# End phase reworked: the last two output blocks finish in PSUM, and their SBUF space joins the residual-input prefetch slots

A Trainium2 kernel in raw Bass, reviewed for correctness before it was run.

## The reference

~~~python
import numpy as np
import jax
import jax.numpy as jnp
def _softmax(x, axis=-1):
    return jax.nn.softmax(x, axis=axis)
def _gelu(x):
    return jax.nn.gelu(x, approximate=True)
def _silu(x):
    return jax.nn.silu(x)
def _sigmoid(x):
    return jax.nn.sigmoid(x)
def _layernorm(x, axis=-1, eps=1e-05):
    m = jnp.mean(x, axis=axis, keepdims=True)
    v = jnp.var(x, axis=axis, keepdims=True)
    return (x - m) / jnp.sqrt(v + eps)
def _scatter_add(tgt, idx, src, axis=0):
    return tgt.at[idx].add(src)
def _segment_sum(src, seg, n):
    return jax.ops.segment_sum(src, seg, n)
kernel_name = 'mk_adaln_ffn_d1_seqx_r4_644fcb'
def setup_inputs(seed: int=0):
    np.random.seed(seed)
    _w = jnp.asarray
    def _rec_inputs():
        import jax
        import jax.numpy as jnp
        _rk = jax.random.key(seed)
        x = -7.109e-05 + 0.9999 * jax.random.normal(jax.random.fold_in(_rk, 1), (128, 64, 512), jnp.float32)
        _lenS = 64 - jax.random.randint(jax.random.fold_in(_rk, 7), (128,), 0, max(1, 64 // 4) + 1, jnp.int32)
        _lenS2 = 64 - jax.random.randint(jax.random.fold_in(_rk, 8), (128,), 0, max(1, 64 // 4) + 1, jnp.int32)
        itok_B_1_198 = jax.random.randint(jax.random.fold_in(_rk, 11), (128,), 1, 199, jnp.int32)
        return (x, itok_B_1_198)
    x, itok_B_1_198 = _rec_inputs()
    def _L0_cond_setup():
        import jax, jax.numpy as jnp
        import numpy as np
        B, C, T = (128, 64, 512)
        S, D = (200, 64)
        key = jax.random.key(seed)
        k1, k2, k3 = jax.random.split(key, 3)
        x = jax.random.normal(k1, (B, C, T), dtype=jnp.float32)
        conditions = jax.random.randint(k2, (B,), 0, S, dtype=jnp.int64)
        weights = jax.random.normal(k3, (S, C, D), dtype=jnp.float32) / jnp.sqrt(jnp.float32(C))
        return {'x': x, 'conditions': conditions, 'weights': weights}
    _L0_cond_all = _L0_cond_setup()
    _L0_cond_in = {k: v for k, v in _L0_cond_all.items() if k in ('weights',)}
    del _L0_cond_all
    def _L0_ffn_setup():
        import jax, jax.numpy as jnp
        import numpy as np
        THRESHOLD = 0.05
        ACT_BITS = 4
        QMAX = 2 ** (ACT_BITS - 1) - 1
        EPS = 1e-08
        def ternarize(W, threshold):
            absW = jnp.abs(W)
            delta = threshold * jnp.max(absW)
            mask = absW > delta
            n = jnp.maximum(jnp.sum(mask), 1)
            alpha = jnp.sum(jnp.where(mask, absW, 0.0)) / n
            Wt = alpha * jnp.sign(W) * mask
            return W + jax.lax.stop_gradient(Wt - W)
        def ternary_linear(x, W, b, threshold=THRESHOLD):
            Wq = ternarize(W, threshold)
            return jnp.einsum('bsd,hd->bsh', x, Wq) + b
        def fp4_activation(x):
            scale = jnp.max(jnp.abs(x)) / QMAX + EPS
            q = jnp.clip(jnp.round(x / scale), -QMAX, QMAX) * scale
            return x + jax.lax.stop_gradient(q - x)
        key = jax.random.key(seed)
        k1, k2, k3, k4, k5 = jax.random.split(key, 5)
        B, S, D, H = (2, 1024, 512, 2048)
        x = jax.random.normal(k1, (B, S, D), dtype=jnp.float32)
        W1 = jax.random.normal(k2, (H, D), dtype=jnp.float32) * (1.0 / np.sqrt(D))
        b1 = jax.random.normal(k3, (H,), dtype=jnp.float32) * 0.02
        W2 = jax.random.normal(k4, (D, H), dtype=jnp.float32) * (1.0 / np.sqrt(H))
        b2 = jax.random.normal(k5, (D,), dtype=jnp.float32) * 0.02
        return {'x': x, 'W1': W1, 'b1': b1, 'W2': W2, 'b2': b2}
    _L0_ffn_all = _L0_ffn_setup()
    _L0_ffn_in = {k: v for k, v in _L0_ffn_all.items() if k in ('W1', 'b1', 'W2', 'b2')}
    del _L0_ffn_all
    return {'x': x, 'itok_B_1_198': itok_B_1_198, 'L0_cond_weights': _L0_cond_in['weights'], 'L0_ffn_W1': _L0_ffn_in['W1'], 'L0_ffn_b1': _L0_ffn_in['b1'], 'L0_ffn_W2': _L0_ffn_in['W2'], 'L0_ffn_b2': _L0_ffn_in['b2']}
def reference(x, itok_B_1_198, L0_cond_weights, L0_ffn_W1, L0_ffn_b1, L0_ffn_W2, L0_ffn_b2):
    import jax
    import jax.numpy as jnp
    def _L0_cond_ref(x, conditions, weights):
        import jax, jax.numpy as jnp
        import numpy as np
        B, C, T = (128, 64, 512)
        S, D = (200, 64)
        w = weights[conditions]
        return jnp.einsum('bct,bcd->bdt', x, w)
    def _L0_ffn_ref(x, W1, b1, W2, b2):
        import jax, jax.numpy as jnp
        import numpy as np
        THRESHOLD = 0.05
        ACT_BITS = 4
        QMAX = 2 ** (ACT_BITS - 1) - 1
        EPS = 1e-08
        def ternarize(W, threshold):
            absW = jnp.abs(W)
            delta = threshold * jnp.max(absW)
            mask = absW > delta
            n = jnp.maximum(jnp.sum(mask), 1)
            alpha = jnp.sum(jnp.where(mask, absW, 0.0)) / n
            Wt = alpha * jnp.sign(W) * mask
            return W + jax.lax.stop_gradient(Wt - W)
        def ternary_linear(x, W, b, threshold=THRESHOLD):
            Wq = ternarize(W, threshold)
            return jnp.einsum('bsd,hd->bsh', x, Wq) + b
        def fp4_activation(x):
            scale = jnp.max(jnp.abs(x)) / QMAX + EPS
            q = jnp.clip(jnp.round(x / scale), -QMAX, QMAX) * scale
            return x + jax.lax.stop_gradient(q - x)
        h = ternary_linear(x, W1, b1)
        h = jax.nn.gelu(h, approximate=False)
        y = ternary_linear(h, W2, b2)
        return fp4_activation(y)
    x = x + _L0_ffn_ref(_L0_cond_ref(x, itok_B_1_198, L0_cond_weights), L0_ffn_W1, L0_ffn_b1, L0_ffn_W2, L0_ffn_b2)
    return x
_drawn_inputs = setup_inputs
def setup_inputs(seed=0):
    import zlib
    import numpy as np
    out = dict(_drawn_inputs(seed))
    spreads = {}
    factors = {}
    for name, (base, spread) in spreads.items():
        noise = np.random.default_rng([zlib.crc32(name.encode()), seed]).standard_normal(out[name].shape)
        drawn = base * np.exp(spread * noise) if base else spread * noise
        out[name] = jnp.asarray(drawn.astype(out[name].dtype))
    for name, factor in factors.items():
        out[name] = (out[name] * factor).astype(out[name].dtype)
    return out
~~~

## The kernel before

This version passed the check below.

Parts that the change does not touch are left out, as marked.

~~~python
import concourse.bass as bass
from concourse import mybir
from concourse.alu_op_type import AluOpType as ALU
from contextlib import ExitStack
FP32 = mybir.dt.float32
FP16 = mybir.dt.float16
I32 = mybir.dt.int32
ACT = mybir.ActivationFunctionType
AX = mybir.AxisListType
RMAX = bass.bass_isa.ReduceOp.max
RADD = bass.bass_isa.ReduceOp.add
P = 128
def build(nc, x, cond, wcond, W1, b1, W2, b2, out):
    B, C, T = x.shape
    S = wcond.shape[0]
    H = W1.shape[0]
    ROWS = B * C
    R = 512
    NB = ROWS // R
    RT = R // P
    KT = T // P
    HT = H // P
    WCH = 4
    HC = HT // WCH
    THRESHOLD, QMAX, EPS = 0.05, 7.0, 1e-8
    TOP = float(2 ** 14)
    TINY = float(2.0 ** -100)
    EXPONENT = 0x7F800000
    MAGIC = 1.5 * 2 ** 23
    HB = 4
    BB = R // C
    HALF = BB // 2
    AHEAD = 6
    TURNS2 = {10: (0, 1), 11: (2, 3), 12: (4, 5), 13: (6, 7), 14: (8, 9), 15: (10, 11)}
    TURNED = sum(len(t) for t in TURNS2.values())
    DIRECT = 2
    x_v = x.rearrange("b c t -> (b c) t").rearrange("(n p) t -> p n t", p=P)
    x_cbt = x.rearrange("b c t -> c b t")
    out_v = out.rearrange("b c t -> (b c) t").rearrange("(n p) t -> p n t", p=P)
    w_rows = wcond.rearrange("s c d -> (s c) d")
    W1_v = W1.rearrange("(j p) t -> p j t", p=P)
    W2_v = W2.rearrange("(n p) h -> p n h", p=P)
    ctx = ExitStack()
    with ctx:
        def sb(name, shape, dt):
            return ctx.enter_context(nc.sbuf_tensor(name, shape, dt))
        def pb(name, shape, dt):
            return ctx.enter_context(nc.psum_tensor(name, shape, dt))
        def sem(name):
            return ctx.enter_context(nc.semaphore(name))
        NY = NB - 2
        y = sb("y", [P, NY, RT, T], FP32)
        yx = sb("yx", [P, RT, T], FP32)
        yc = sb("yc", [P, RT, T], FP32)
        wts = sb("wts", [P, 2 * KT * H + 2 * HT * R], FP16)
        T1T = wts[:, 0:KT * H].rearrange("p (k h) -> p k h", k=KT)
        T2T = wts[:, KT * H:2 * KT * H].rearrange("p (j n) -> p j n", j=HT)
        hsp = wts[:, 2 * KT * H:].rearrange("p (a j r) -> p a j r", a=2, j=HT)
        g = sb("g", [P, HB, R], FP32)
        xs = sb("xs", [P, BB, T], FP16)
        b2b = sb("b2b", [P, T], FP32)
        wg = sb("wg", [P, BB, C], FP32)
        ws = sb("ws", [P, 2, BB, C], FP16)
        condb = sb("condb", [P, B], I32)
        idx = sb("idx", [P, B], I32)
        ids = sb("ids", [P, BB], I32)
        ident = sb("ident", [P, P], FP16)
        ident2 = sb("ident2", [P, P], FP16)
        nident = sb("nident", [P, P], FP16)
        idf = sb("idf", [HT, HT], FP32)
        ones = sb("ones", [P, P], FP16)
        b1r = sb("b1r", [HT, P], FP32)
        b1t = sb("b1t", [P, HT], FP32)
        st = sb("st", [P, 128], FP32)
        ymax = sb("ymax", [P, NB * RT], FP32)
        PIECES = [(b, slice(m, m + 1)) for b in (0, 1) for m in (0, 1)] + [(b, slice(0, 2)) for b in range(2, NB)]
        def y_of(b):
            return y[:, b, :, :] if b < NY else (yx, yc)[b - NY][:, :, :]
        def y_piece(b, m):
            return y_of(b).rearrange("p (m n) t -> p m n t", m=2)[:, m, :, :]
        xd = yx[:, :, :]
        csp = yc[:, :, :].bitcast(FP16).rearrange("p r t -> p (r t)")\
            .rearrange("p (a k r) -> p a k r", a=2, k=KT)
        def f16(ap):
            return ap.bitcast(FP16).rearrange("p s r t -> p (s r t)")
        w1abs = y[:, 0:4, :, :].rearrange("p s r t -> p (s r) t")
        w1s = y[:, 4:8, :, :].rearrange("p s r t -> p (s r) t")
        w2s = y[:, 8:12, :, :].rearrange("p s r t -> p (s r t)").rearrange("p (n h) -> p n h", n=RT)
        pos1 = f16(y[:, 12:14, :, :]).rearrange("p (j t) -> p j t", j=HT)
        mask1 = hsp[:, 0, :, :]
        tern2 = f16(y[:, 0:2, :, :]).rearrange("p (n h) -> p n h", n=RT)
        neg2 = f16(y[:, 2:4, :, :]).rearrange("p (n h) -> p n h", n=RT)
        dump_v = y[:, 12, :, :].rearrange("p r t -> p (r t)")
        dump_a = y[:, 13, :, :].rearrange("p r t -> p (r t)")
        xdirect = [hsp[:, 1, 0:HT // 2, :].rearrange("p j r -> p (j r)").bitcast(FP32).rearrange("p (r t) -> p r t", r=RT),
                   y[:, 4, :, :]]
        wdirect = ws[:, :, :, :].rearrange("p a b d -> p (a b d)").bitcast(FP32)\
            .rearrange("p (r n) -> p r n", r=RT)
        cf = g[:, :, :]
        def place(ap):
            return ap.rearrange("p (m n t) -> p m n t", m=2, n=2)
        t1_rows = T1T.rearrange("p k h -> p (k h)").bitcast(FP32)
        rest = wts[:, KT * H:].bitcast(FP32)
        parts = rest.rearrange("p (w m n t) -> p w m n t", w=3, m=4, n=2)
        xtail = [place(t1_rows[:, 0:RT * T]), place(t1_rows[:, RT * T:]),
                 place(g[:, :, :].rearrange("p j r -> p (j r)")),
                 place(xs[:, :, :].rearrange("p b t -> p (b t)").bitcast(FP32))]
        xtail += [parts[:, w, 0:2, :, :] for w in range(3)]
        xtail += [parts[:, 0:2, 2, :, :], parts[:, 0:2, 3, :, :], parts[:, 2, 2:4, :, :]]
        XS = len(xtail)
        APART = (7, 8)
        idt = xs[:, 0, 0:2 * B].bitcast(I32)
        slots = iter(range(128))
        def stat(n=1):
            s = [next(slots) for _ in range(n)]
            return st[:, s[0]:s[0] + n]
        wm1, wm2 = stat(WCH), stat(WCH)
        mx1, mx1r = stat(2), stat(2)
        mx2, mx2r = stat(), stat()
        dl1, nd1, dl2, nd2 = stat(), stat(), stat(), stat()
        rs1, rs1s, rs1r = stat(WCH), stat(), stat()
        ts2 = stat(WCH)
        n1, n1c, sm1, alpha1, alpha1p = stat(), stat(), stat(), stat(), stat()
        sp2, sn2 = stat(RT), stat(RT)
        sp2s, sn2s = stat(), stat()
        rt2, rt2r = stat(2), stat(2)
        sm2 = stat()
        xw, xwr, bxw, pxw, rxw, sxw = (stat(2) for _ in range(6))
        cinv = stat(2)
        nn2, n2, n2c, alpha2 = stat(), stat(), stat(), stat()
        pm, ms, mr = stat(KT), stat(2), stat(2)
        bc, pc, rc, s_c = stat(), stat(), stat(), stat()
        bh, bh2, ph, rh, s_h = stat(), stat(), stat(), stat(), stat()
        ascale, yscale = stat(), stat()
        ym, ymr, qs, qi = stat(), stat(), stat(), stat()
        magp, magn, zero, first_gelu = stat(), stat(), stat(), stat()
        psH = pb("psH", [P, HB, R], FP32)
        psC = pb("psC", [P, KT, HALF * C], FP32)
        psY = pb("psY", [P, 2, T], FP32)
        psC0 = psH[:, 0:2, :].rearrange("p i (k r) -> p (i k) r", k=2)
        psL = [psY[:, 0, :], psY[:, 1, :]] + [psC[:, :, :].rearrange("p k r -> p (k r)")[:, i * T:(i + 1) * T]
                                              for i in range(2)]
        psN = [psC[:, :, :].rearrange("p k r -> p (k r)")[:, 0:T], psH[:, 2, :]]
        cond_loaded, b1_loaded, b2_loaded = sem("cond_loaded"), sem("b1_loaded"), sem("b2_loaded")
        w1_loaded = [sem(f"w1_loaded{c}") for c in range(WCH)]
        w2_loaded = [sem(f"w2_loaded{c}") for c in range(RT)]
        w_gathered = [sem("w_gathered0"), sem("w_gathered1")]
        pool_waited = sem("pool_waited")
        pool_step, consts_made, ids_made = sem("pool_step"), sem("consts_made"), sem("ids_made")
        b1_turned, zero_made = sem("b1_turned"), sem("zero_made")
        b1_ready = sem("b1_ready")
        w1abs_made = sem("w1abs_made")
        relu_summed = sem("relu_summed")
        max1_part, max1_all = sem("max1_part"), sem("max1_all")
        max2_part, max2_all = sem("max2_part"), sem("max2_all")
        sum1_part, sum1_all = sem("sum1_part"), sem("sum1_all")
        sum2_part, sum2_all = sem("sum2_part"), sem("sum2_all")
        delta1_ready = sem("delta1_ready")
        t1_made, t2_made = sem("t1_made"), sem("t2_made")
        diagonal_cleared = sem("diagonal_cleared")
        w_turned, w_stored = sem("w_turned"), sem("w_stored")
        n1_counted, n2_counted = sem("n1_counted"), sem("n2_counted")
        n_read = sem("n_read")
        xd_loaded, xdirect_loaded = sem("xd_loaded"), sem("xdirect_loaded")
        xw_part, xw_all, xscale_ready = sem("xw_part"), sem("xw_all"), sem("xscale_ready")
        xhi_made, x_split = sem("xhi_made"), sem("x_split")
        w2_summed = sem("w2_summed")
        c_made, c_copied = sem("c_made"), sem("c_copied")
        cmax_part, cmax_all = sem("cmax_part"), sem("cmax_all")
        cscale_ready, hscale_ready = sem("cscale_ready"), sem("hscale_ready")
        chi_made, c_split = sem("chi_made"), sem("c_split")
        h_summed, g_made, hhi_made, h_split = sem("h_summed"), sem("g_made"), sem("hhi_made"), sem("h_split")
        quarters_used = sem("quarters_used")
        y_summed, y_stored, y_maxed = sem("y_summed"), sem("y_stored"), sem("y_maxed")
        dve_step = sem("dve_step")
        ymax_part, ymax_all, q_ready = sem("ymax_part"), sem("ymax_all"), sem("q_ready")
        xt_loaded = [sem(f"xt_loaded{s}") for s in range(XS)]
        q_rounded, q_clipped, q_whole, o_made = sem("q_rounded"), sem("q_clipped"), sem("q_whole"), sem("o_made")
        o_stored = sem("o_stored")
        block = ctx.enter_context(nc.Block())
        @block.sync
        def _(sp):
            def load_direct(b):
                sp.dma_start(xdirect[b], x_v[:, b * RT:(b + 1) * RT, :]).then_inc(xdirect_loaded, 16)
            def load_half(n, first_batch):
                for a in range(2):
                    sp.dma_start(xd[a * C:(a + 1) * C, :, :], x_cbt[:, bass.ds(first_batch, HALF), :])\
                        .then_inc(xd_loaded, 16)
            sp.dma_start(condb[:, :], cond.rearrange("(a b) -> a b", a=1).to_broadcast([P, B])).then_inc(cond_loaded, 16)
            for c in range(WCH):
                sp.dma_start(w1s[:, c * HC:(c + 1) * HC, :], W1_v[:, c * HC:(c + 1) * HC, :]).then_inc(w1_loaded[c], 16)
            load_direct(0)
            sp.wait_ge(w_gathered[1], 16 * HALF)
            for n in range(RT):
                sp.dma_start(w2s[:, n, :], W2_v[:, n, :]).then_inc(w2_loaded[n], 16)
            load_half(0, DIRECT * BB)
            sp.wait_ge(t1_made, WCH)
            sp.wait_ge(w1abs_made, WCH)
            load_direct(1)
            with sp.Fori(1, 2 * (NB - DIRECT)) as n:
                sp.wait_ge(x_split, n)
                load_half(n, n * HALF + DIRECT * BB)
            def load_tail(b):
                for m in (slice(0, 1), slice(1, 2)) if b % XS in APART else (slice(0, 2),):
                    rows = slice(b * RT + 2 * m.start, b * RT + 2 * m.stop)
                    sp.dma_start(xtail[b % XS][:, m, :, :], x_v[:, rows, :].rearrange("p (m n) t -> p m n t", n=2))\
                        .then_inc(xt_loaded[b % XS], 16)
            sp.wait_ge(h_summed, NB * HT)
            sp.wait_ge(c_made, 2 * NB)
            for b in range(2):
                load_tail(b)
            sp.wait_ge(h_split, NB * HT)
            for b in range(2, 4):
                load_tail(b)
            sp.wait_ge(quarters_used, 2)
            for b in range(4, 7):
                load_tail(b)
            sp.wait_ge(quarters_used, 3)
            load_tail(7)
            sp.wait_ge(y_summed, NB * RT)
            for b in range(8, XS):
                load_tail(b)
            for n, (b, m) in enumerate(PIECES):
                sp.wait_ge(o_made, n + 1)
                sp.dma_start(out_v[:, b * RT + 2 * m.start:b * RT + 2 * m.stop, :],
                             y_of(b)[:, 2 * m.start:2 * m.stop, :]).then_inc(o_stored, 16)
                if m.stop == 2 and b + XS < NB:
                    load_tail(b + XS)
            sp.wait_ge(o_stored, 16 * len(PIECES))
        @block.gpsimd
        def _(pool):
            steps = [0]
            def link(ins):
                steps[0] += 1
                ins.then_inc(pool_step, 1)
                pool.wait_ge(pool_step, steps[0])
            nc.gpsimd.iota(idx[0:C, :], [[0, B]], base=0, channel_multiplier=1)
            link(nc.gpsimd.iota(idx[C:P, :], [[0, B]], base=0, channel_multiplier=1))
            pool.wait_ge(cond_loaded, 16)
            link(nc.gpsimd.tensor_scalar(idt, condb[:, :], 0.0, float(S), ALU.is_lt, ALU.mult))
            link(nc.gpsimd.tensor_tensor(idt, idt, condb[:, :], ALU.add))
# ... lines 242 to 244 left out
            def gather(b, columns, direct=False):
# ... lines 246 to 248 left out
                for j in range(BB):
                    side = slice(j % 2 * C, (j % 2 + 1) * C)
                    nc.gpsimd.indirect_dma_start(
                        out=wdirect[side, j // 2, side] if direct else wg[:, j, :], out_offset=None, in_=w_rows[:, :],
                        in_offset=bass.IndirectOffsetOnAxis(ap=ids[0:C if direct else P, j:j + 1],
                                                            axis=0)).then_inc(w_gathered[j // HALF], 16)
            pool.wait_ge(diagonal_cleared, 1)
            gather(0, idx[:, 0:BB], direct=True)
# ... lines 257 to 285 left out
            block_step(0, idx[:, 2 * BB:3 * BB])
            with pool.Fori(1, NB - 2) as i:
                pool.wait_ge(x_split, 2 * i)
                block_step(i, idx[:, bass.ds((i + 2) * BB, BB)])
            all_max_c(NB - 1)
            pool.wait_ge(ymax_part, 1)
            nc.gpsimd.partition_all_reduce(ymr, ym, P, RMAX).then_inc(ymax_all, 1)
        @block.tensor
        def _(pe):
            def condition(b, half, direct=False):
                if direct:
                    pe.wait_ge(xdirect_loaded, 16 * b + 16)
                    pe.wait_ge(w_gathered[half], 16 * HALF * (b + 1))
                else:
                    pe.wait_ge(x_split, 2 * (b - DIRECT) + half + 1)
                if not (direct and b == 0):
                    pe.wait_ge(c_copied, 2 * b + half)
                for k in range(KT):
                    tk = slice(k * P, (k + 1) * P)
                    if direct:
                        for j in range(RT // 2):
                            r = half * RT // 2 + j
                            o = (psC0 if b == 0 and half == 1 else psC)[:, k, j * P:(j + 1) * P]
                            last = nc.tensor.matmul(o, xdirect[b][:, r, tk], wdirect[:, r, :], start=True, stop=True)
                        continue
                    for j in range(HALF):
                        n = half * HALF + j
                        for a in range(2):
# ... lines 314 to 316 left out
            def first(b, j, wait_bank=True):
                if wait_bank:
                    pe.wait_ge(g_made, HT * b + j - HB + 1)
                for k in range(KT):
                    for a in range(2):
# ... lines 322 to 324 left out
            def second(b, r, wait_bank=True):
                if wait_bank:
                    pe.wait_ge(y_stored, RT * b + r - 1)
                for j in range(HT):
                    if r == 0:
                        pe.wait_ge(h_split, HT * b + j + 1)
                    for a in range(2):
                        last = nc.tensor.matmul(psY[:, r % 2, :], hsp[:, a, j, r * P:(r + 1) * P], T2T[:, j, :],
                                                start=(j == 0 and a == 0), stop=(j == HT - 1 and a == 1))
                last.then_inc(y_summed, 1)
            def count(bank, masks, ended, sem_ended, begun):
                for m in range(len(masks)):
                    last = nc.tensor.matmul(psN[bank], ones[:, :], masks[m], start=(begun and m == 0),
                                            stop=(ended and m == len(masks) - 1))
                if ended:
                    last.then_inc(sem_ended, 1)
            def turn(n, pieces):
                if n >= 2:
                    pe.wait_ge(w_stored, n - 1)
                for q, piece in enumerate(pieces):
                    for m, (part, factor) in enumerate(piece):
                        last = nc.tensor.matmul(psY[:, n % 2, q * P:(q + 1) * P], part, factor[:, :],
                                                start=(m == 0), stop=(m == len(piece) - 1))
                last.then_inc(w_turned, 1)
            def turn1(j):
                pe.wait_ge(t1_made, j // HC + 1)
                tk = [slice(k * P, (k + 1) * P) for k in range(KT)]
                turn(j, [((pos1[:, j, t], ident2), (mask1[:, j, t], nident)) for t in tk])
            def turn2(j):
# ... lines 354 to 358 left out
            def count2(c):
                pe.wait_ge(t2_made, c + 1)
                hc = slice(c * HC * P, (c + 1) * HC * P)
                count(1, [neg2[:, n, hc] for n in range(RT)], c == WCH - 1, n2_counted, c == 0)
            pe.wait_ge(consts_made, 1)
            pe.wait_ge(b1_loaded, 16)
            nc.tensor.transpose(psY[:, 0, 0:HT], b1r[:, :], idf[:, :]).then_inc(b1_turned, 1)
            condition(0, 0, direct=True)
            condition(0, 1, direct=True)
# ... lines 368 to 379 left out
            for j in range(HT):
                pe.wait_ge(w_stored, j + 1)
                first(0, j, wait_bank=j >= HB)
                if AHEAD + j < HT:
                    turn1(AHEAD + j)
# ... lines 385 to 401 left out
                if not first_block:
                    condition(i + 1, 1)
                second(i, 1, wait_bank=not first_block)
                for r in range(2, RT):
                    second(i, r)
                pe.wait_ge(c_split, i + 2)
                if first_block:
                    pe.wait_ge(n_read, 2)
                for j in range(HT):
                    first(i + 1, j)
            block_step(0, True)
            with pe.Fori(1, NB - 1) as i:
                block_step(i, False)
            def last_second(r, j, last):
                for a in range(2):
                    ins = nc.tensor.matmul(psL[r], hsp[:, a, j, r * P:(r + 1) * P], T2T[:, j, :],
                                           start=(j == 0 and a == 0), stop=(last and a == 1))
                return ins
            pe.wait_ge(y_stored, RT * (NB - 1))
            pe.wait_ge(c_copied, 2 * NB)
            for j in range(3 * HT // 4):
                pe.wait_ge(h_split, HT * (NB - 1) + j + 1)
                for r in range(RT):
                    ins = last_second(r, j, False)
                if j % (HT // 4) == HT // 4 - 1:
                    ins.then_inc(quarters_used, 1)
            for r in range(RT):
                for j in range(3 * HT // 4, HT):
                    if r == 0:
                        pe.wait_ge(h_split, HT * (NB - 1) + j + 1)
                    ins = last_second(r, j, j == HT - 1)
                ins.then_inc(y_summed, 1)
        @block.scalar
        def _(act):
            act.dma_start(b1r[:, :], b1.rearrange("(j p) -> j p", p=P)).then_inc(b1_loaded, 16)
            act.dma_start(b2b[:, :], b2.rearrange("(a n) -> a n", a=1).to_broadcast([P, T])).then_inc(b2_loaded, 16)
            def copy_c(b, half, direct=False):
                act.wait_ge(c_made, 2 * b + half + 1)
                rows = slice(half * HALF * C, (half + 1) * HALF * C)
                bank = psC0 if direct and b == 0 and half == 1 else psC[:, :, :]
                nc.scalar.activation(cf[:, :, rows], bank, ACT.Copy,
                                     scale=1.0 if direct else cinv[:, half:half + 1]).then_inc(c_copied, 1)
            def high_x(n, half):
                act.wait_ge(xscale_ready, n + 1)
                js = slice(half * HALF, (half + 1) * HALF)
                nc.scalar.activation(xs[:, js, :], xd, ACT.Copy, scale=sxw[:, 0:1])
                nc.scalar.activation(ws[:, 0, js, :], wg[:, js, :], ACT.Copy, scale=sxw[:, 1:2]).then_inc(xhi_made, 1)
            def high_c(b):
                act.wait_ge(cscale_ready, b + 1)
                act.wait_ge(c_copied, 2 * b + 2)
                nc.scalar.activation(csp[:, 0, :, :], cf, ACT.Copy, scale=s_c).then_inc(chi_made, 1)
            def gelu(b, j, wait_slot=True):
                act.wait_ge(h_summed, HT * b + j + 1)
                if wait_slot:
                    act.wait_ge(h_split, HT * b + j - HB + 1)
                nc.scalar.activation(g[:, j % HB, :], psH[:, j % HB, :], ACT.Gelu, bias=b1t[:, j:j + 1],
                                     scale=ascale).then_inc(g_made, 1)
            def high_h(b, j):
                act.wait_ge(g_made, HT * b + j + 1)
                nc.scalar.activation(hsp[:, 0, j, :], g[:, j % HB, :], ACT.Copy, scale=s_h).then_inc(hhi_made, 1)
            def hidden(b, beside):
                act.wait_ge(hscale_ready, b + 1)
                act.wait_ge(c_split, b + 1)
                for j in range(HT):
                    gelu(b, j, wait_slot=j >= HB)
                    if j:
                        high_h(b, j - 1)
                    beside(j)
                high_h(b, HT - 1)
            def store1(j):
                act.wait_ge(w_turned, j + 1)
                nc.scalar.activation(T1T[:, :, j * P:(j + 1) * P],
                                     psY[:, j % 2, :].rearrange("p (k h) -> p k h", k=KT), ACT.Copy).then_inc(w_stored, 1)
            def store2(j):
                act.wait_ge(w_turned, HT + j + 1)
                nc.scalar.activation(T2T[:, j, :], psY[:, j % 2, :], ACT.Copy).then_inc(w_stored, 1)
            act.wait_ge(zero_made, 1)
            nc.scalar.activation(first_gelu, zero, ACT.Gelu)
            for c in range(WCH):
                act.wait_ge(w1_loaded[c], 16)
                nc.scalar.activation(w1abs[:, c * HC:(c + 1) * HC, :], w1s[:, c * HC:(c + 1) * HC, :], ACT.Abs)\
                    .then_inc(w1abs_made, 1)
            act.wait_ge(delta1_ready, 1)
            act.wait_ge(w1abs_made, WCH)
            def relu1(c):
                dump = T2T[:, c * HC:(c + 1) * HC, :]
                nc.scalar.activation(dump, w1abs[:, c * HC:(c + 1) * HC, :], ACT.Relu, bias=nd1,
                                     accum_out=rs1[:, c:c + 1]).then_inc(relu_summed, 1)
# ... lines 490 to 498 left out
            for j in range(HC, AHEAD + 1):
                store1(j)
            act.wait_ge(relu_summed, WCH)
            def stores(j):
                if AHEAD + 1 + j < HT:
# ... lines 504 to 507 left out
            for j in range(TURNED, 3 * HC):
                store2(j)
            act.wait_ge(h_split, HT)
            copy_c(1, 0, direct=True)
            copy_c(1, 1, direct=True)
            for j in range(3 * HC, HT):
                store2(j)
            for n in range(RT):
                nc.scalar.activation(dump_a, w2s[:, n, :], ACT.Relu, bias=nd2, accum_out=sp2[:, n:n + 1])\
                    .then_inc(w2_summed, 1)
                act.wait_ge(w2_summed, n + 1)
            def block_step(i, copied=False, last=False):
                if not copied:
                    act.wait_ge(h_split, HT * i + HT)
                    copy_c(i + 1, 0)
                    copy_c(i + 1, 1)
                high_c(i + 1)
                if not last:
                    high_x(2 * i, 0)
                hidden(i + 1, lambda j: high_x(2 * i + 1, 1) if j == 5 and not last else None)
            block_step(0, copied=True)
            with act.Fori(1, NB - 2) as i:
                block_step(i)
            block_step(NB - 2, last=True)
            act.wait_ge(q_ready, 1)
            def rounded(n):
                piece_y = y_piece(*PIECES[n])
                nc.scalar.activation(piece_y, piece_y, ACT.Identity, scale=qi, bias=magp).then_inc(q_rounded, 1)
            def whole(n):
                act.wait_ge(q_clipped, n + 1)
                piece_y = y_piece(*PIECES[n])
                nc.scalar.activation(piece_y, piece_y, ACT.Identity, bias=magn).then_inc(q_whole, 1)
            rounded(0)
            for n in range(1, len(PIECES)):
                rounded(n)
                whole(n - 1)
            whole(len(PIECES) - 1)
        @block.vector
        def _(dve):
            steps = [0]
            def link(ins):
                steps[0] += 1
                ins.then_inc(dve_step, 1)
                dve.wait_ge(dve_step, steps[0])
            def bits(ap):
                return ap.bitcast(I32)
            def max_c(b, lk):
                dve.wait_ge(c_copied, 2 * b + 2)
# ... lines 556 to 578 left out
            def low_h(b, j):
                dve.wait_ge(hhi_made, HT * b + j + 1)
                nc.vector.scalar_tensor_tensor(out=hsp[:, 1, j, :], in0=g[:, j % HB, :], scalar=s_h,
                                               in1=hsp[:, 0, j, :], op0=ALU.mult, op1=ALU.subtract).then_inc(h_split, 1)
            def store_y(b, r, tile_y, bank=None):
                dve.wait_ge(y_summed, RT * b + r + 1)
                nc.vector.scalar_tensor_tensor(out=tile_y, in0=psY[:, r % 2, :] if bank is None else bank, scalar=yscale, in1=b2b[:, :],
                                               op0=ALU.mult, op1=ALU.add).then_inc(y_stored, 1)
            def max_y(b, r, tile_y, slot, wait_last=True):
                dve.wait_ge(y_stored, RT * b + r + 1)
                if wait_last:
                    dve.wait_ge(y_maxed, RT * b + r)
                nc.vector.tensor_reduce(slot, tile_y, AX.X, ALU.max, apply_absolute_value=True).then_inc(y_maxed, 1)
            def ternary2(c):
                hc = slice(c * HC * P, (c + 1) * HC * P)
                link(nc.vector.tensor_scalar(neg2[:, :, hc], w2s[:, :, hc], nd2, None, ALU.is_lt))
                nc.vector.scalar_tensor_tensor(out=tern2[:, :, hc], in0=w2s[:, :, hc], scalar=dl2, in1=neg2[:, :, hc],
                                               op0=ALU.is_gt, op1=ALU.subtract,
                                               accum_out=ts2[:, c:c + 1]).then_inc(t2_made, 1)
            def max_xw(n, half, b):
                dve.wait_ge(xd_loaded, 32 * n + 32)
                dve.wait_ge(w_gathered[half], 16 * HALF * b + 16 * HALF)
                js = slice(half * HALF, (half + 1) * HALF)
                nc.vector.tensor_reduce(xw[:, 0:1], xd, AX.XY, ALU.max, apply_absolute_value=True)
                nc.vector.tensor_reduce(xw[:, 1:2], wg[:, js, :], AX.XY, ALU.max, apply_absolute_value=True)\
# ... lines 604 to 613 left out
            def low_x(n, half):
                dve.wait_ge(xhi_made, n + 1)
                dve.wait_ge(xscale_ready, n + 1)
                js = slice(half * HALF, (half + 1) * HALF)
                def flat(ap):
                    return ap.rearrange("p b t -> p (b t)")
# ... lines 620 to 634 left out
            dve.wait_ge(b1_turned, 1)
            nc.vector.tensor_copy(b1t[:, :], psY[:, 0, 0:HT]).then_inc(b1_ready, 1)
            dve.wait_ge(b1_ready, 1)
            nc.vector.tensor_reduce(mx1[:, 1:2], b1t[:, :], AX.X, ALU.max, apply_absolute_value=True)
# ... lines 639 to 666 left out
            dve.wait_ge(n1_counted, 1)
            nc.vector.tensor_reduce(n1, psN[0], AX.X, ALU.add).then_inc(n_read, 1)
            dve.wait_ge(n_read, 1)
            link(nc.vector.tensor_scalar(n1c, n1, 1.0, None, ALU.max))
# ... lines 671 to 697 left out
            dve.wait_ge(n2_counted, 1)
            nc.vector.tensor_reduce(nn2, psN[1], AX.X, ALU.add).then_inc(n_read, 1)
            dve.wait_ge(w2_summed, RT)
            link(nc.vector.tensor_reduce(sp2s, sp2, AX.X, ALU.add))
# ... lines 702 to 712 left out
            dve.wait_ge(b2_loaded, 16)
            def block_step(i, tile_y, slot, lk, first_block, last_block=False):
                store_y(i, 0, tile_y(0))
                max_y(i, 0, tile_y(0), slot(0), wait_last=not first_block)
                max_c(i + 1, lk)
                scale_c(i + 1, lk)
                scale_h(i + 1, lk)
                store_y(i, 1, tile_y(1))
                low_c(i + 1)
                max_y(i, 1, tile_y(1), slot(1))
                if not last_block:
                    max_xw(2 * i, 0, i + 2)
                store_y(i, 2, tile_y(2))
                max_y(i, 2, tile_y(2), slot(2))
                if not last_block:
                    scale_xw(2 * i, 0, lk)
                    low_x(2 * i, 0)
                store_y(i, 3, tile_y(3))
                max_y(i, 3, tile_y(3), slot(3))
                lk(nc.vector.tensor_scalar(yscale, ph, 1.0 / TOP, alpha2, ALU.mult, ALU.mult))
                for j in range(HT):
# ... lines 734 to 742 left out
            def tiles_of(b):
                return lambda r: y_of(b)[:, r, :], lambda r: ymax[:, RT * b + r:RT * b + r + 1]
            block_step(0, *tiles_of(0), link, True)
            STEPS = 19
            start = steps[0] - STEPS
            with dve.Fori(1, NY) as i:
                done = [0]
                def lk(ins):
                    done[0] += 1
                    ins.then_inc(dve_step, 1)
                    dve.wait_ge(dve_step, STEPS * i + (start + done[0]))
                block_step(i, lambda r: y[:, bass.ds(i, 1), r, :].rearrange("p s t -> p (s t)"),
                           lambda r: ymax[:, bass.ds(RT * i + r, 1)], lk, False)
                assert done[0] == STEPS, done
            steps[0] += STEPS * (NY - 1)
            block_step(NB - 2, *tiles_of(NB - 2), link, False, last_block=True)
            tile_y, slot = tiles_of(NB - 1)
            for r in range(RT):
                store_y(NB - 1, r, tile_y(r), psL[r])
                max_y(NB - 1, r, tile_y(r), slot(r))
            dve.wait_ge(y_maxed, RT * NB)
            nc.vector.tensor_reduce(ym, ymax[:, :], AX.X, ALU.max).then_inc(ymax_part, 1)
            dve.wait_ge(ymax_all, 1)
            link(nc.vector.tensor_scalar(qs, ymr, 1.0 / QMAX, EPS, ALU.mult, ALU.add))
            nc.vector.reciprocal(qi, qs).then_inc(q_ready, 1)
            def clipped(n):
                dve.wait_ge(q_rounded, n + 1)
                piece_y = y_piece(*PIECES[n])
                nc.vector.tensor_scalar(piece_y, piece_y, MAGIC + QMAX, MAGIC - QMAX, ALU.min, ALU.max)\
                    .then_inc(q_clipped, 1)
            def added(n):
                b, m = PIECES[n]
                dve.wait_ge(q_whole, n + 1)
                dve.wait_ge(xt_loaded[b % XS], (32 if b % XS in APART else 16) * (b // XS + 1))
                nc.vector.scalar_tensor_tensor(out=y_piece(b, m), in0=y_piece(b, m), scalar=qs,
                                               in1=xtail[b % XS][:, m, :, :], op0=ALU.mult, op1=ALU.add)\
                    .then_inc(o_made, 1)
            for n in range(len(PIECES) + 1):
                if n < len(PIECES):
                    clipped(n)
                if n:
                    added(n - 1)
_INS = ['x', 'itok_B_1_198', 'L0_cond_weights', 'L0_ffn_W1', 'L0_ffn_b1', 'L0_ffn_W2', 'L0_ffn_b2']
def kernel(**inputs):
    import numpy as _np
    import concourse.bacc as _bacc
    from concourse import mybir as _mybir
    from concourse.bass_utils import run_bass_kernel_spmd as _run
    nc = _bacc.Bacc("TRN2", target_bir_lowering=False, num_devices=1,
                    dynamic_dma_scratch_size=4096)
    arrays, args = {}, []
    for name in _INS:
        a = _np.ascontiguousarray(inputs[name])
        arrays[f"in_{name}"] = a
        args.append(nc.dram_tensor(f"in_{name}", a.shape, _mybir.dt.from_np(a.dtype), kind="ExternalInput").ap())
    out = nc.dram_tensor("out_0", arrays["in_x"].shape, FP32, kind="ExternalOutput").ap()
    build(nc, *args, out)
    r = _run(nc, [arrays], core_ids=[0])
    return r.results[0]["out_0"]
~~~

## The change

The quantise-and-add tail needs SBUF space to prefetch the residual `x`. The change keeps the last block's `y` in the PSUM banks where its matmuls accumulated, and has ScalarE copy block 14 from `yx` into the four hidden-layer banks, which frees `yx` and `yc` as two more prefetch slots (12 instead of 10). PSUM becomes one 8-bank tensor, so each of these blocks is a single four-bank operand. Their final sum is written over the prefetched `x` and stored from there.

~~~diff
--- before.py
+++ after.py
@@ -74,11 +74,13 @@
         st = sb("st", [P, 128], FP32)
         ymax = sb("ymax", [P, NB * RT], FP32)
         PIECES = [(b, slice(m, m + 1)) for b in (0, 1) for m in (0, 1)] + [(b, slice(0, 2)) for b in range(2, NB)]
         def y_of(b):
-            return y[:, b, :, :] if b < NY else (yx, yc)[b - NY][:, :, :]
+            return y[:, b, :, :] if b < NY else (yx[:, :, :], psEnd[1])[b - NY]
         def y_piece(b, m):
-            return y_of(b).rearrange("p (m n) t -> p m n t", m=2)[:, m, :, :]
+            return (y_of(b) if b < NY else psEnd[b - NY]).rearrange("p (m n) t -> p m n t", m=2)[:, m, :, :]
+        def out_piece(b, m):
+            return y_piece(b, m) if b < NY else xtail[b % XS][:, m, :, :]
         xd = yx[:, :, :]
         csp = yc[:, :, :].bitcast(FP16).rearrange("p r t -> p (r t)")\
             .rearrange("p (a k r) -> p a k r", a=2, k=KT)
         def f16(ap):
@@ -102,14 +104,16 @@
         t1_rows = T1T.rearrange("p k h -> p (k h)").bitcast(FP32)
         rest = wts[:, KT * H:].bitcast(FP32)
         parts = rest.rearrange("p (w m n t) -> p w m n t", w=3, m=4, n=2)
         xtail = [place(t1_rows[:, 0:RT * T]), place(t1_rows[:, RT * T:]),
-                 place(g[:, :, :].rearrange("p j r -> p (j r)")),
-                 place(xs[:, :, :].rearrange("p b t -> p (b t)").bitcast(FP32))]
+                 place(yc[:, :, :].rearrange("p r t -> p (r t)")),
+                 place(xs[:, :, :].rearrange("p b t -> p (b t)").bitcast(FP32)),
+                 place(yx[:, :, :].rearrange("p r t -> p (r t)")),
+                 place(g[:, :, :].rearrange("p j r -> p (j r)"))]
         xtail += [parts[:, w, 0:2, :, :] for w in range(3)]
         xtail += [parts[:, 0:2, 2, :, :], parts[:, 0:2, 3, :, :], parts[:, 2, 2:4, :, :]]
         XS = len(xtail)
-        APART = (7, 8)
+        APART = (9, 10)
         idt = xs[:, 0, 0:2 * B].bitcast(I32)
         slots = iter(range(128))
         def stat(n=1):
             s = [next(slots) for _ in range(n)]
@@ -133,15 +137,15 @@
         bh, bh2, ph, rh, s_h = stat(), stat(), stat(), stat(), stat()
         ascale, yscale = stat(), stat()
         ym, ymr, qs, qi = stat(), stat(), stat(), stat()
         magp, magn, zero, first_gelu = stat(), stat(), stat(), stat()
-        psH = pb("psH", [P, HB, R], FP32)
-        psC = pb("psC", [P, KT, HALF * C], FP32)
-        psY = pb("psY", [P, 2, T], FP32)
-        psC0 = psH[:, 0:2, :].rearrange("p i (k r) -> p (i k) r", k=2)
-        psL = [psY[:, 0, :], psY[:, 1, :]] + [psC[:, :, :].rearrange("p k r -> p (k r)")[:, i * T:(i + 1) * T]
-                                              for i in range(2)]
-        psN = [psC[:, :, :].rearrange("p k r -> p (k r)")[:, 0:T], psH[:, 2, :]]
+        ps = pb("ps", [P, HB + 4, T], FP32)
+        psH = ps[:, 0:HB, :]
+        psC = ps[:, HB:HB + 2, :].rearrange("p i (k r) -> p (i k) r", k=KT // 2)
+        psY = ps[:, HB + 2:, :]
+        psC0 = psH[:, 0:2, :].rearrange("p i (k r) -> p (i k) r", k=KT // 2)
+        psN = [ps[:, HB, :], ps[:, 2, :]]
+        psEnd = [ps[:, 0:HB, :], ps[:, HB:, :]]
         cond_loaded, b1_loaded, b2_loaded = sem("cond_loaded"), sem("b1_loaded"), sem("b2_loaded")
         w1_loaded = [sem(f"w1_loaded{c}") for c in range(WCH)]
         w2_loaded = [sem(f"w2_loaded{c}") for c in range(RT)]
         w_gathered = [sem("w_gathered0"), sem("w_gathered1")]
@@ -170,8 +174,9 @@
         cscale_ready, hscale_ready = sem("cscale_ready"), sem("hscale_ready")
         chi_made, c_split = sem("chi_made"), sem("c_split")
         h_summed, g_made, hhi_made, h_split = sem("h_summed"), sem("g_made"), sem("hhi_made"), sem("h_split")
         quarters_used = sem("quarters_used")
+        y_moved = sem("y_moved")
         y_summed, y_stored, y_maxed = sem("y_summed"), sem("y_stored"), sem("y_maxed")
         dve_step = sem("dve_step")
         ymax_part, ymax_all, q_ready = sem("ymax_part"), sem("ymax_all"), sem("q_ready")
         xt_loaded = [sem(f"xt_loaded{s}") for s in range(XS)]
@@ -206,25 +211,28 @@
                     sp.dma_start(xtail[b % XS][:, m, :, :], x_v[:, rows, :].rearrange("p (m n) t -> p m n t", n=2))\
                         .then_inc(xt_loaded[b % XS], 16)
             sp.wait_ge(h_summed, NB * HT)
             sp.wait_ge(c_made, 2 * NB)
-            for b in range(2):
+            for b in range(4):
                 load_tail(b)
+            sp.wait_ge(y_moved, 1)
+            sp.wait_ge(y_maxed, (NB - 1) * RT)
+            load_tail(4)
             sp.wait_ge(h_split, NB * HT)
-            for b in range(2, 4):
-                load_tail(b)
+            load_tail(5)
             sp.wait_ge(quarters_used, 2)
-            for b in range(4, 7):
+            for b in range(6, 9):
                 load_tail(b)
             sp.wait_ge(quarters_used, 3)
-            load_tail(7)
+            load_tail(9)
             sp.wait_ge(y_summed, NB * RT)
-            for b in range(8, XS):
+            for b in range(10, XS):
                 load_tail(b)
             for n, (b, m) in enumerate(PIECES):
                 sp.wait_ge(o_made, n + 1)
-                sp.dma_start(out_v[:, b * RT + 2 * m.start:b * RT + 2 * m.stop, :],
-                             y_of(b)[:, 2 * m.start:2 * m.stop, :]).then_inc(o_stored, 16)
+                rows = slice(b * RT + 2 * m.start, b * RT + 2 * m.stop)
+                sp.dma_start(out_v[:, rows, :].rearrange("p (m n) t -> p m n t", n=2), out_piece(b, m))\
+                    .then_inc(o_stored, 16)
                 if m.stop == 2 and b + XS < NB:
                     load_tail(b + XS)
             sp.wait_ge(o_stored, 16 * len(PIECES))
         @block.gpsimd
@@ -413,9 +421,9 @@
             with pe.Fori(1, NB - 1) as i:
                 block_step(i, False)
             def last_second(r, j, last):
                 for a in range(2):
-                    ins = nc.tensor.matmul(psL[r], hsp[:, a, j, r * P:(r + 1) * P], T2T[:, j, :],
+                    ins = nc.tensor.matmul(psEnd[1][:, r, :], hsp[:, a, j, r * P:(r + 1) * P], T2T[:, j, :],
                                            start=(j == 0 and a == 0), stop=(last and a == 1))
                 return ins
             pe.wait_ge(y_stored, RT * (NB - 1))
             pe.wait_ge(c_copied, 2 * NB)
@@ -528,9 +536,12 @@
             block_step(0, copied=True)
             with act.Fori(1, NB - 2) as i:
                 block_step(i)
             block_step(NB - 2, last=True)
+            act.wait_ge(y_stored, RT * (NB - 1))
+            nc.scalar.activation(psEnd[0], yx[:, :, :], ACT.Copy).then_inc(y_moved, 1)
             act.wait_ge(q_ready, 1)
+            act.wait_ge(y_moved, 1)
             def rounded(n):
                 piece_y = y_piece(*PIECES[n])
                 nc.scalar.activation(piece_y, piece_y, ACT.Identity, scale=qi, bias=magp).then_inc(q_rounded, 1)
             def whole(n):
@@ -757,9 +768,9 @@
             steps[0] += STEPS * (NY - 1)
             block_step(NB - 2, *tiles_of(NB - 2), link, False, last_block=True)
             tile_y, slot = tiles_of(NB - 1)
             for r in range(RT):
-                store_y(NB - 1, r, tile_y(r), psL[r])
+                store_y(NB - 1, r, tile_y(r), tile_y(r))
                 max_y(NB - 1, r, tile_y(r), slot(r))
             dve.wait_ge(y_maxed, RT * NB)
             nc.vector.tensor_reduce(ym, ymax[:, :], AX.X, ALU.max).then_inc(ymax_part, 1)
             dve.wait_ge(ymax_all, 1)
@@ -773,9 +784,9 @@
             def added(n):
                 b, m = PIECES[n]
                 dve.wait_ge(q_whole, n + 1)
                 dve.wait_ge(xt_loaded[b % XS], (32 if b % XS in APART else 16) * (b // XS + 1))
-                nc.vector.scalar_tensor_tensor(out=y_piece(b, m), in0=y_piece(b, m), scalar=qs,
+                nc.vector.scalar_tensor_tensor(out=out_piece(b, m), in0=y_piece(b, m), scalar=qs,
                                                in1=xtail[b % XS][:, m, :, :], op0=ALU.mult, op1=ALU.add)\
                     .then_inc(o_made, 1)
             for n in range(len(PIECES) + 1):
                 if n < len(PIECES):
~~~

## The check

The check is the build for the chip, then a run in the instruction-level simulator with its race detector on. The run must end, and the outputs must be finite and agree with the reference within bounds. The ways it can end:

A. it passes
B. a data race: two accesses to the same memory (SBUF, PSUM or DRAM) that nothing orders, a PSUM bank conflict among them
C. a semaphore race: a wait that different increments can meet, or an increment or clear that is not ordered with a wait and can change what the wait sees
D. deadlock or hang: instructions wait on each other for ever, whether the build finds the cycle, the simulator stops, or the run times out
E. NaN or inf turns up in an output or on the way
F. wrong values: finite, but they differ from the reference by more than the check allows
G. a read of memory that was never written or still holds another tile's data, or an access out of bounds
H. the build refuses the kernel: no space, an operand or instruction that the hardware rules do not allow, or a check of the builder such as low-precision accumulation
I. the chip stops the program with an error

## The review, before the run

Constants: NB=16, RT=4, HT=16, NY=14, 18 pieces, XS=12.

**PSUM layout.** `ps` is [P, 8, 512] fp32, exactly eight banks. psH is banks 0-3, psC 4-5, psY 6-7. The psC rearrange gives [P, 4, 256] at stride 256, as before. `psN` is still banks 4 and 2. Each `last_second` output `psEnd[1][:, r, :]` is one whole bank with its own `start`.

**Banks 4-7.** PE waits `y_stored` 60 (psY drained) and `c_copied` 32 (psC drained) before writing. DVE `store_y(15, r)` waits `y_summed` 60+r+1, which follows the last matmul into bank 4+r. PE then writes only higher banks, so the in-place store shares no bank with it. `max_y` waits `y_stored`. ACT reaches these banks only after `q_ready`, behind `y_maxed` 64.

**Banks 0-3.** This is the new ACT copy `nc.scalar.activation(psEnd[0], yx[:, :, :], ACT.Copy)`.
- PE's last writes are `first(15, j)`. The ACT gelus waited for `h_summed` up to 256.
- The gelu reads are finished because `high_h(15, 15)` waits `g_made` 256.
- The source is complete because of `act.wait_ge(y_stored, RT * (NB - 1))`. Those stores precede block 15's `low_h` in DVE order, so no cycle forms.
- The later ACT read-back is covered by `act.wait_ge(y_moved, 1)`.

**Bank conflicts in the tail.** Piece 16 is banks 0-3 and piece 17 is banks 4-7. `rounded(17)` can overlap `clipped(16)`, `whole(16)` can overlap `clipped(17)`, and `whole(17)` can overlap `added(16)`. Each pair uses disjoint banks. Within a piece, `q_rounded`, `q_clipped` and `q_whole` serialise the engines. The Trainium skill's PSUM page makes bank × quadrant the collision unit, and no pair shares one.

**Slot reuse.**
- Slots 0 and 1 (T1T) load after `h_summed` 256, as before.
- Slot 2 (`yc`, alias `csp`): PE's last csp reads are in `first(15, *)`, covered by `h_summed` 256. ACT and DVE work on csp precedes `c_split` 16, on which PE waited. `yc` no longer holds y.
- Slot 3 (`xs`) now loads earlier, without `h_split`. Its last reader is `condition(15, 1)`, covered by `c_made` 32. `high_x` and `low_x` precede it through `x_split`.
- Slot 4 (`yx`): `y_moved` covers ACT's read and `y_maxed` 60 covers DVE's `max_y(14, 3)`. The last `xd` use is ordered as before.
- Slot 5 (`g`) loads after `h_split` 256.
- Slots 6-8 need j 0..7 finished (`quarters_used` 2). Slot 9 needs j 8..11 (3). Slots 10 and 11 follow `y_summed` 64. `APART = (9, 10)` names exactly the slots striding across two `w` parts.

**Counts on reload.** Only b=0..3 reload, as 12..15 into slots 0..3, after `o_made` for the whole earlier block. `added` then waits 16·2=32. Slots 9 and 10 receive two DMAs once and wait 32.

**Final sum.** For b=14 and 15, `out_piece` is slot 14%12=2 (`yc`) and 15%12=3 (`xs` as fp32). Output and `in1` are the same access pattern elementwise, and `in0` is the only PSUM tensor input. That respects the VectorE limit of one PSUM tensor input stated on the Trainium skill's PSUM page. The store waits `o_made`, and nothing writes those slots afterwards.

**Shapes and dtypes.** Output DMAs are [P, 1 or 2, 2, 512] on both sides, with row order m·2+n, matching `load_tail`. Every ACT and DVE write to PSUM is fp32. Four banks are 2048 elements, inside the 4K ScalarE limit. `psEnd` and `xtail` are bound before the closures that use them run.

**Progress.** SP's added `y_moved` wait needs only ACT finishing `hidden(15)` and y 14, neither of which waits for tail loads.

**Numerics.** y stays fp32 and the arithmetic is unchanged.

Least trust goes to the early loads of slots 2 and 3 and the four-bank ACT write over psH. The waits above close the first; `high_h(15, 15)` and `h_summed` close the second. A builder objection to multi-bank engine writes remains a small risk.

A 0.90, B 0.04, C 0.01, D 0.01, E 0.005, F 0.01, G 0.01, H 0.01, I 0.005

Forecast: A

## The result

The version passed the check.

## Which parts matter

Each of these was run through the same check:

- the change without its part at lines 210 to 226 (from `for b in range(2):`) of the kernel before: was refused by the build ("AssertionError: assertion failed: matches!(in_space, MemoryType::SB | MemoryType::DRAM) /   line 807, in kernel: build(nc, *args, out) /   line 186, in build: @block.sync")

## Why

The run shows that the version passes. The orderings below are read from the code.

**Banks 4-7, block 15.** PE starts only after `pe.wait_ge(y_stored, RT * (NB - 1))`, which is 60, and `pe.wait_ge(c_copied, 2 * NB)`, which is 32. By then the old contents of the psY and psC banks have been read. The last quarter of each sum finishes one bank at a time. `store_y(NB - 1, r, tile_y(r), tile_y(r))` waits for `y_summed` at 60 + r + 1, so DVE rewrites bank 4 + r in place while PE can only be in a higher bank. An increment placed before a bank's last matmul would let DVE read that bank while PE may still write it (not run).

**Banks 0-3, block 14.** PE's last writes there are the `first(15, j)` matmuls, and the ACT gelus wait for `h_summed` up to 256. `high_h` for j = 15 waits for `g_made` 256, so every gelu read is complete before the copy writes. The source is complete by `act.wait_ge(y_stored, RT * (NB - 1))`. ACT reads the copy back only after `act.wait_ge(y_moved, 1)`.

**`yx` as slot 4.** Two readers must finish before x lands there. `sp.wait_ge(y_moved, 1)` covers the ACT copy, and `sp.wait_ge(y_maxed, (NB - 1) * RT)` covers the DVE maximum of block 14. Loading slot 4 before them would let the DMA overwrite `y` that is still being read (not run).

**The other early loads.** Slot 2 is `yc`, the space of `csp`, and slot 3 is `xs`. Their last PE readers are covered by `h_summed` 256 and `c_made` 32. Slot 5 is `g` and loads after `h_split` 256. Slots 6 to 11 keep the `quarters_used` and `y_summed` gates that the same regions had at indices 4 to 9, and `APART` moves by the same two.

**The store.** Blocks 14 and 15 now have their `y` in PSUM, so `added` writes through `out_piece` into the prefetched x. These are slots 14 % 12 = 2 and 15 % 12 = 3, and the DMA leaves from there. Slots 2 and 3 reload once, after `o_made` for blocks 2 and 3, and `added` then waits for 32. The store of a block from 4 on triggers no reload, so nothing overwrites the results before they are stored.

The run with a part left out bears on this store. With the old sync code kept, its store names `y_of(b)[:, 2 * m.start:2 * m.stop, :]`, and for block 15 `y_of` is now `psEnd[1]`. The build stopped in `@block.sync` with "assertion failed: matches!(in_space, MemoryType::SB | MemoryType::DRAM)". The DMA source was in PSUM.

**What is not settled.** The part left out held the load schedule and the store together, and the build stopped before any simulation. No run therefore shows that each new wait is needed. The wait for `y_stored` 60 on ACT may already be implied: the gelus of block 15 wait for `h_split`, whose `low_h` increments appear to follow those stores on DVE. Several increments, those of `c_made` and `h_summed` among them, stand in lines left out above. No run shows whether the tail became faster.

## On a chip

The simulator run does not show timing on the chip or an actual PSUM collision there. The Trainium skill's PSUM page states that two engines in one bank and quadrant at once raise an error and can corrupt data; by the code, concurrent engines in the tail use disjoint banks. No chip run is shown.

## The review in hindsight

The forecast was right. What decided it was following each recycled region to its last reader: `yx` through `y_moved` and `y_maxed` 60, `yc` through `h_summed` 256, `xs` through `c_made` 32. Splitting the tail into banks 0-3 and 4-7 closed the overlap of ACT and DVE across pieces 16 and 17.

There is one gap. The review says of the final sum that `out_piece` is slot 2 or 3 and that the store waits for `o_made`. It never says why the destination had to leave PSUM. `y_of(15)` is now a PSUM operand, and the store line before the change would have handed it to a DMA, which is what the build refused in the run with the part left out. Checking the memory space of every DMA operand after `y_of` changed would have made that explicit.

The remaining doubt about multi-bank engine writes was not borne out: the build accepted the four-bank operands. The review argued that the waits on SP cover the readers; no run tests whether each of them is needed.

## What to carry to other kernels

When a buffer moves from SBUF to PSUM, look up every use of its accessor and check each DMA operand, because the builder refuses a DMA whose source is in PSUM. Route the last elementwise step into SBUF and store from there.
When freed space becomes a prefetch slot, list the last reader and the last writer on every engine, and any DMA on that space, and find a wait on the loading queue that covers each one. When several engines share PSUM, check the overlap by bank, since a collision does not need the same address.
